# First full version: hand-synchronised fused layer (layernorm, 16-head attention with split float32r operands, gated FFN, residual) driven by one shared step order on five engines

A Trainium2 kernel in raw Bass, reviewed for correctness before it was run.

## The reference

~~~python
import numpy as np
import jax
import jax.numpy as jnp
def _softmax(x, axis=-1):
    return jax.nn.softmax(x, axis=axis)
def _gelu(x):
    return jax.nn.gelu(x, approximate=True)
def _silu(x):
    return jax.nn.silu(x)
def _sigmoid(x):
    return jax.nn.sigmoid(x)
def _layernorm(x, axis=-1, eps=1e-05):
    m = jnp.mean(x, axis=axis, keepdims=True)
    v = jnp.var(x, axis=axis, keepdims=True)
    return (x - m) / jnp.sqrt(v + eps)
def _scatter_add(tgt, idx, src, axis=0):
    return tgt.at[idx].add(src)
def _segment_sum(src, seg, n):
    return jax.ops.segment_sum(src, seg, n)
kernel_name = 'mk_recurrent_d1_jaxref_r8_d03f1b'
def setup_inputs(seed: int=0):
    np.random.seed(seed)
    _w = jnp.asarray
    def _L0_attn_setup():
        import jax, jax.numpy as jnp
        import numpy as np
        B, SQ, H = (2, 256, 256)
        NH = 16
        HN = H // NH
        key = jax.random.key(seed)
        ks = jax.random.split(key, 6)
        query = jax.random.normal(ks[0], (B, SQ, H), dtype=jnp.float32)
        k_in = jax.random.normal(ks[1], (B, SQ, H), dtype=jnp.float32)
        v_in = jax.random.normal(ks[2], (B, SQ, H), dtype=jnp.float32)
        Wqkv = jax.random.normal(ks[3], (3 * H, H), dtype=jnp.float32) * (1.0 / np.sqrt(H))
        Wproj = jax.random.normal(ks[4], (H, H), dtype=jnp.float32) * (1.0 / np.sqrt(H))
        bproj = jnp.zeros((H,), dtype=jnp.float32)
        return {'query': query, 'key': k_in, 'value': v_in, 'Wqkv': Wqkv, 'Wproj': Wproj, 'bproj': bproj}
    _L0_attn_in = _L0_attn_setup()
    def _L0_ffn_setup():
        import jax, jax.numpy as jnp
        import numpy as np
        L, N, E, H, K = (256, 8, 256, 1024, 8)
        key = jax.random.key(seed)
        ks = jax.random.split(key, 6)
        return {'x': jax.random.normal(ks[0], (L, N, E), dtype=jnp.float32), 'proj1': jax.random.normal(ks[1], (H, E), dtype=jnp.float32) * 0.02, 'proj1_bias': jax.random.normal(ks[2], (H,), dtype=jnp.float32) * 0.02, 'proj2': jax.random.normal(ks[3], (E, H), dtype=jnp.float32) * 0.02, 'proj2_bias': jax.random.normal(ks[4], (E,), dtype=jnp.float32) * 0.02, 'gate_w': jax.random.normal(ks[5], (E, K), dtype=jnp.float32)}
    _L0_ffn_in = _L0_ffn_setup()
    _d = {'L0_attn_query': _L0_attn_in['query'], 'L0_attn_key': _L0_attn_in['key'], 'L0_attn_value': _L0_attn_in['value'], 'L0_attn_Wqkv': _L0_attn_in['Wqkv'], 'L0_attn_Wproj': _L0_attn_in['Wproj'], 'L0_attn_bproj': _L0_attn_in['bproj'], 'L0_ffn_proj1': _L0_ffn_in['proj1'], 'L0_ffn_proj1_bias': _L0_ffn_in['proj1_bias'], 'L0_ffn_proj2': _L0_ffn_in['proj2'], 'L0_ffn_proj2_bias': _L0_ffn_in['proj2_bias'], 'L0_ffn_gate_w': _L0_ffn_in['gate_w']}
    _x0 = _d['L0_attn_query']
    _d['L0_attn_query'] = jax.random.normal(jax.random.fold_in(jax.random.key(seed), 1), (4, 256, 256), dtype=_x0.dtype)
    del _x0
    return _d
def reference(L0_attn_query, L0_attn_key, L0_attn_value, L0_attn_Wqkv, L0_attn_Wproj, L0_attn_bproj, L0_ffn_proj1, L0_ffn_proj1_bias, L0_ffn_proj2, L0_ffn_proj2_bias, L0_ffn_gate_w):
    def _L0_attn_ref(query, key, value, Wqkv, Wproj, bproj):
        import jax, jax.numpy as jnp
        import numpy as np
        B, SQ, H = (2, 256, 256)
        NH = 16
        HN = H // NH
        b, sq, h = query.shape
        nh, hn = (NH, HN)
        norm = 1.0 / jnp.sqrt(jnp.asarray(hn, query.dtype))
        x = jnp.transpose(query, (1, 0, 2)).reshape(sq * b, h)
        mixed = x @ Wqkv.T
        mixed = mixed.reshape(sq, b, nh, 3, hn)
        q = mixed[..., 0, :]
        k = mixed[..., 1, :]
        v = mixed[..., 2, :]
        q = q.reshape(sq, b * nh, hn).transpose(1, 0, 2)
        k = k.reshape(sq, b * nh, hn).transpose(1, 0, 2)
        v = v.reshape(sq, b * nh, hn).transpose(1, 0, 2)
        attn = jnp.einsum('gqd,gkd->gqk', q, k) * norm
        attn = jax.nn.softmax(attn, axis=-1)
        ctx = jnp.einsum('gqk,gkd->gqd', attn, v)
        ctx = ctx.reshape(nh, b, sq, hn)
        ctx = jnp.transpose(ctx, (2, 1, 0, 3)).reshape(sq * b, h)
        out = ctx @ Wproj.T + bproj
        out = out.reshape(sq, b, h)
        return jnp.transpose(out, (1, 0, 2))
    def _L0_ffn_ref(x, proj1, proj1_bias, proj2, proj2_bias, gate_w):
        import jax, jax.numpy as jnp
        import numpy as np
        L, N, E, H, K = (256, 8, 256, 1024, 8)
        dst = jnp.argmax(jnp.einsum('lne,ek->lnk', x, gate_w), axis=-1)
        h = jax.nn.gelu(jnp.einsum('lne,he->lnh', x, proj1) + proj1_bias, approximate=False)
        out = jnp.einsum('lnh,eh->lne', h, proj2) + proj2_bias
        del dst
        return out
    x = L0_attn_query
    xn = _layernorm(x, axis=-1)
    s = _L0_attn_ref(xn, L0_attn_key, L0_attn_value, L0_attn_Wqkv, L0_attn_Wproj, L0_attn_bproj)
    g = _silu(_L0_ffn_ref(xn, L0_ffn_proj1, L0_ffn_proj1_bias, L0_ffn_proj2, L0_ffn_proj2_bias, L0_ffn_gate_w))
    x = x + s * g
    return x
_drawn_inputs = setup_inputs
def setup_inputs(seed=0):
    import zlib
    import numpy as np
    out = dict(_drawn_inputs(seed))
    spreads = {'L0_attn_bproj': (0.0, 2.0)}
    factors = {'L0_attn_Wqkv': 6.253,
     'L0_attn_Wproj': 6.218,
     'L0_ffn_proj1': 5.661,
     'L0_ffn_proj1_bias': 8.0,
     'L0_ffn_proj2': 4.859,
     'L0_ffn_proj2_bias': 8.0}
    for name, (base, spread) in spreads.items():
        noise = np.random.default_rng([zlib.crc32(name.encode()), seed]).standard_normal(out[name].shape)
        drawn = base * np.exp(spread * noise) if base else spread * noise
        out[name] = jnp.asarray(drawn.astype(out[name].dtype))
    for name, factor in factors.items():
        out[name] = (out[name] * factor).astype(out[name].dtype)
    return out
~~~

## The kernel

A first version; none has passed the check yet.

The kernel computes `x + attn(ln(x)) * silu(ffn(ln(x)))` for 1024 tokens in one launch, with every semaphore written by hand. QKV, scores and the first FFN layer run as float32r matmuls on hi/lo operand pairs. For scores the three products are stacked in the contraction rows, and two more rows carry the negated row maximum, so the transposed scores can go straight into `Exp`. One `build_order()` list drives PE, ACT and DVE. SBUF is a 205 KiB arena in which dead buffers are overlaid by later ones, and the eight PSUM banks are split into score, general and transpose rings.

~~~python
import concourse.bass as bass
from concourse import mybir
from contextlib import ExitStack
B, SQ, E = 4, 256, 256
NH, HN = 16, 16
F = 1024
P = 128
TOK = B * SQ
TT = TOK // P
HALF = TOK // 2
KC = E // P
FC = F // P
EPS = 1e-5
SCALE = HN ** -0.5
HP = NH // 2
GROUPS = B * 4
STK = 48
STM = STK + 2
VW = HN + 1
def build_order():
    order = [("XT", 0)] + [("QK", 0, i) for i in range(4)] + [("XT", 1)]
    order += [("V", 0, p) for p in range(2)] + [("QK", 1, i) for i in range(4)] + [("V", 1, p) for p in range(2)]
    scores, ffn1 = [("S", n) for n in range(B * HP)], [("F1", n) for n in range(2 * FC)]
    order += ffn1[:3]
    early = 24
    rest = ffn1[3:]
    for n in range(early):
        order.append(scores[n])
        if n % HP == 2 and n > HP:
            order.append(("MT", n // HP - 1))
        if n * len(rest) // early != (n + 1) * len(rest) // early:
            order.append(rest[n * len(rest) // early])
    late = scores[early:]
    parts = [("F2", n) for n in range(16)]
    order += parts[:1]
    parts = parts[1:]
    for g in range(GROUPS):
        order += [("ST", 2 * g), ("ST", 2 * g + 1)]
        if g == 1:
            order.append(("MT", 2))
        order += late[:2]
        late = late[2:]
        if g == 6:
            order.append(("MT", 3))
        if parts and g < 4:
            order += parts[:2]
            parts = parts[2:]
        elif parts:
            order += parts[:1]
            parts = parts[1:]
        if g >= 1:
            order.append(("PV", g - 1))
        if g >= 2:
            order.append(("CT", g - 2))
            order += after_ct(g - 2)
    order += [("PV", GROUPS - 1), ("CT", GROUPS - 2)] + after_ct(GROUPS - 2)
    order += [("CT", GROUPS - 1)] + after_ct(GROUPS - 1)
    return order
def after_ct(g):
    b, j = divmod(g, 4)
    if b == 1:
        return [("BT", 0, j)]
    if b == 3:
        return [("BT", 1, j), ("PJ", j)]
    return []
def layer_kernel(nc, x, wqkv, w1, b1, w2, b2, wp, bp, out):
    f32, f32r = mybir.dt.float32, mybir.dt.float32r
    ALU, ACT, AX = mybir.AluOpType, mybir.ActivationFunctionType, mybir.AxisListType
    order = build_order()
    def steps(*kinds):
        return [s for s in order if s[0] in kinds]
    ctx = ExitStack()
    with ctx:
        def sem(name):
            return ctx.enter_context(nc.semaphore(name))
        slab = 205 * 256
        arena = ctx.enter_context(nc.sbuf_tensor("arena", [P, slab], f32))
        base = nc.sbuf_base - slab * 4
        used = [0]
        def at(name, shape, dtype, where=None):
            size = 4
            for n in shape[1:]:
                size *= n
            if where is None:
                where = used[0]
                used[0] += (size + 31) // 32 * 32
                assert used[0] <= slab * 4, (name, used[0])
            return nc.alloc_sbuf_tensor_at(name, shape, dtype, offset=base + where)
        KB = 1024
        hT_at = used[0]
        hT = at("hT", [P, FC, TOK], f32)
        xs = at("xs", [P, TT, E], f32, hT_at + 8 * KB)
        wqkv_raw = at("wqkv_raw", [P, KC, 3 * E], f32, hT_at + 16 * KB)
        w1_raw = at("w1_raw", [P, KC, F], f32, hT_at + 22 * KB)
        stage_at = used[0]
        stage = at("stage", [P, 2, 4, 2, HALF], f32r)
        PT = at("PT", [P, 4, 2, 2, SQ], f32, stage_at)
        ctxn = at("ctxn", [P, 4, 2, E], f32, stage_at + 16 * KB)
        ctxT = at("ctxT", [P, KC, 4, SQ], f32, stage_at + 24 * KB)
        qs = at("qs", [P, HP, TOK], f32r)
        ks = at("ks", [P, HP, TOK], f32r)
        xTh_at = used[0]
        xTh = at("xTh", [P, KC, TOK], f32r)
        xTl_at = used[0]
        xTl = at("xTl", [P, KC, TOK], f32r)
        xb = at("xb", [P, TT, E], f32, xTh_at)
        fin = at("fin", [P, 2, 2, E], f32, xTl_at)
        bg = at("bg", [P, 2, E], f32, xTl_at + 4 * KB)
        w1h = at("w1h", [P, KC, F], f32r)
        w1l = at("w1l", [P, KC, F], f32r)
        w2s = at("w2s", [P, FC, E], f32)
        wps = at("wps", [P, KC, E], f32)
        wq_at = used[0]
        wqh = at("wqh", [P, KC, 3 * E], f32r)
        wql = at("wql", [P, KC, 3 * E], f32r)
        gate = at("gate", [P, TT, E], f32, wq_at)
        yh = at("yh", [P, 2, E], f32, wq_at + 8 * KB)
        th = at("th", [P, 2, E], f32, wq_at + 10 * KB)
        VA = at("VA", [P, TT, NH, VW], f32)
        ident = at("ident", [P, P], f32)
        ones = at("ones", [2, TOK], f32)
        cd = at("cd", [P, 2, SQ], f32)
        b1s = at("b1s", [P, FC], f32)
        b2s = at("b2s", [P, E], f32)
        b2h = at("b2h", [P, E], f32)
        bps = at("bps", [P, E], f32)
        stats = at("stats", [P, TT, 6], f32)
        mv = at("mv", [P, TT, 2], f32)
        veps = at("veps", [P, TT], f32)
        mhalf = at("mhalf", [P, TT], f32)
        rstd = at("rstd", [P, TT], f32)
        negm = at("negm", [P, B, 2, 2, HP], f32)
        mm = at("mm", [2 * HP * 2, B, 2, P], f32r)
        rc = at("rc", [P, 2, 2, 4], f32)
        SC = ctx.enter_context(nc.psum_tensor("SC", [P, 2, 2, 2, SQ], f32))
        G = ctx.enter_context(nc.psum_tensor("G", [P, 3, HALF], f32))
        T = ctx.enter_context(nc.psum_tensor("T", [P, HALF], f32))
        PV = G[:, 2, 0:SQ]
        x_in = [sem(f"x_in{i}") for i in range(4)]
        wqkv_in, w1_in, w2_in, wp_in, bias_in = (sem(n) for n in ("wqkv_in", "w1_in", "w2_in", "wp_in", "bias_in"))
        x_again = sem("x_again")
        stored = [sem(f"stored{j}") for j in range(4)]
        ident_set, ident_ready, ones_ready, va_ones, mhalf_set = (
            sem(n) for n in ("ident_set", "ident_ready", "ones_ready", "va_ones", "mhalf_set"))
        wqkv_hi, wqkv_lo, w1_hi, w1_lo = (sem(n) for n in ("wqkv_hi", "wqkv_lo", "w1_hi", "w1_lo"))
        stats_done, mv_done, veps_done, rstd_done, xn_done = (
            sem(n) for n in ("stats_done", "mv_done", "veps_done", "rstd_done", "xn_done"))
        xt_made, xt_hi, xt_lo = sem("xt_made"), sem("xt_hi"), sem("xt_lo")
        qk_made, qk_hi, qk_lo = sem("qk_made"), sem("qk_hi"), sem("qk_lo")
        v_made, v_out, f1_made, gelu_done = sem("v_made"), sem("v_out"), sem("f1_made"), sem("gelu_done")
        stacked = [sem(f"stacked{h}") for h in range(2)]
        ones_rows = sem("ones_rows")
        s_made, max_done, st_made, exp_done = sem("s_made"), sem("max_done"), sem("st_made"), sem("exp_done")
        mt_made, m_hi, m_lo = sem("mt_made"), sem("m_hi"), sem("m_lo")
        m_rows = [sem(f"m_rows{b}") for b in range(B)]
        pv_made, cd_out, ct_made, rc_done, norm_done = (
            sem(n) for n in ("pv_made", "cd_out", "ct_made", "rc_done", "norm_done"))
        bt_made, bt_out = sem("bt_made"), sem("bt_out")
        f2_made, b2_half, yh_done, th_done, gate_done, bg_done, xb_done = (
            sem(n) for n in ("f2_made", "b2_half", "yh_done", "th_done", "gate_done", "bg_done", "xb_done"))
        pj_made, gated, fin_done = sem("pj_made"), sem("gated"), sem("fin_done")
        count = {}
        def nth(kind):
            count[kind] = count.get(kind, 0) + 1
            return count[kind]
        g_uses, g_free = [], []
        for s in steps("XT", "QK", "V", "F1"):
            for part in range(2 if s[0] == "XT" else 1):
                g_uses.append((s, part))
                g_free.append(({"XT": xt_lo, "QK": qk_lo, "V": v_out, "F1": gelu_done}[s[0]], nth("G" + s[0])))
        g_bank = {use: n % 3 for n, use in enumerate(g_uses)}
        sc_uses = steps("S", "ST")
        sc_free = [({"S": max_done, "ST": exp_done}[s[0]], s[1] + 1) for s in sc_uses]
        sc_slot = {s: n % 2 for n, s in enumerate(sc_uses)}
        t_uses = steps("MT", "CT", "BT")
        t_free = [({"MT": m_lo, "CT": norm_done, "BT": bt_out}[s[0]], nth("T" + s[0])) for s in t_uses]
        bt_index = {s: n for n, s in enumerate(steps("BT"))}
        def wait_free(eng, uses, free, use, ring):
            n = uses.index(use)
            if n >= ring:
                eng.wait_ge(*free[n - ring])
        block = ctx.enter_context(nc.Block())
        @block.sync
        def _(sp):
            x_t = x.rearrange("(t p) e -> p t e", p=P)
            for i in range(4):
                sp.dma_start(xs[:, 2 * i:2 * i + 2, :], x_t[:, 2 * i:2 * i + 2, :]).then_inc(x_in[i], 16)
            sp.dma_start(w2s[:], w2).then_inc(w2_in, 16)
            sp.dma_start(wps[:], wp).then_inc(wp_in, 16)
            sp.wait_ge(ones_ready, 1)
            for par in range(2):
                sp.dma_start(ks[64 * par + STK:64 * par + STM, :, :].bitcast(f32),
                             ones[0:2, None, :].to_broadcast([2, HP, TOK])).then_inc(ones_rows, 16)
            for h in range(2):
                cols = slice(h * HALF, (h + 1) * HALF)
                for i in range(4):
                    stack, parts = (qs, (0, 0, 1)) if i < 2 else (ks, (0, 1, 0))
                    sp.wait_ge(qk_hi, 4 * h + i + 1)
                    sp.wait_ge(qk_lo, 4 * h + i + 1)
                    for n, part in enumerate(parts):
                        row = 64 * (i % 2) + HN * n
                        sp.dma_start(stack[row:row + HN, :, cols].bitcast(f32),
                                     stage[:, h, i, part, :].bitcast(f32)).then_inc(stacked[h], 16)
            for b in range(B):
                sp.wait_ge(m_hi, b + 1)
                sp.wait_ge(m_lo, b + 1)
                for qt in range(2):
                    for part in range(2):
                        c = b * SQ + qt * P
                        sp.dma_start(qs[STK + part:P:64, :, c:c + P].bitcast(f32),
                                     mm[qt * NH:(qt + 1) * NH, b, part, :].bitcast(f32)).then_inc(m_rows[b], 16)
            sp.wait_ge(f1_made, 2 * FC)
            sp.dma_start(xb[:], x_t).then_inc(x_again, 16)
            for j in range(4):
                sp.wait_ge(fin_done, j + 1)
                sp.dma_start(out.rearrange("(t p) e -> p t e", p=P)[:, 2 * j:2 * j + 2, :],
                             fin[:, j % 2, :, :]).then_inc(stored[j], 16)
            for j in range(4):
                sp.wait_ge(stored[j], 16)
        @block.gpsimd
        def _(pool):
            nc.gpsimd.memset(mhalf[:], -0.5).then_inc(mhalf_set, 1)
            nc.gpsimd.memset(ident[:], 0.0).then_inc(ident_set, 1)
            pool.wait_ge(ident_set, 1)
            nc.gpsimd.affine_select(out=ident[:], in_=ident[:], compare_op=ALU.not_equal, fill=1.0, base=0,
                                    pattern=[[-1, P]], channel_multiplier=1).then_inc(ident_ready, 1)
            nc.gpsimd.memset(ones[:], 1.0).then_inc(ones_ready, 1)
            pool.wait_ge(mhalf_set, 1)
            for h in range(2):
                pool.wait_ge(veps_done, h + 1)
                nc.gpsimd.tensor_tensor(rstd[:, 4 * h:4 * h + 4], veps[:, 4 * h:4 * h + 4],
                                        mhalf[:, 4 * h:4 * h + 4], ALU.pow).then_inc(rstd_done, 1)
            nc.gpsimd.memset(VA[:, :, :, HN:VW], 1.0).then_inc(va_ones, 1)
            for kc in range(KC):
                pool.wait_ge(w1_hi, kc + 1)
                nc.gpsimd.tensor_tensor(w1l[:, kc, :], w1_raw[:, kc, :], w1h[:, kc, :].bitcast(f32),
                                        ALU.subtract).then_inc(w1_lo, 1)
            pool.wait_ge(x_again, 16)
            pool.wait_ge(bias_in, 48)
            for b in range(B):
                pool.wait_ge(gate_done, b + 1)
                if b >= 1:
                    pool.wait_ge(xb_done, b)
                nc.gpsimd.tensor_tensor(bg[:], gate[:, 2 * b:2 * b + 2, :],
                                        bps[:, None, :].to_broadcast([P, 2, E]), ALU.mult).then_inc(bg_done, 1)
                pool.wait_ge(bg_done, b + 1)
                nc.gpsimd.tensor_tensor(xb[:, 2 * b:2 * b + 2, :], xb[:, 2 * b:2 * b + 2, :], bg[:],
                                        ALU.add).then_inc(xb_done, 1)
        @block.scalar
        def _(act):
            act.dma_start(wqkv_raw[:], wqkv).then_inc(wqkv_in, 16)
            act.dma_start(w1_raw[:], w1).then_inc(w1_in, 16)
            act.dma_start(b1s[:], b1).then_inc(bias_in, 16)
            act.dma_start(b2s[:], b2.to_broadcast([P, E])).then_inc(bias_in, 16)
            act.dma_start(bps[:], bp.to_broadcast([P, E])).then_inc(bias_in, 16)
            act.wait_ge(wqkv_in, 16)
            for kc in range(KC):
                nc.scalar.activation(wqh[:, kc, :], wqkv_raw[:, kc, :], ACT.Copy).then_inc(wqkv_hi, 1)
            n_xt = n_qk = n_v = n_f1 = n_mt = n_bt = n_f2 = 0
            for s in order:
                if s[0] == "XT":
                    h = s[1]
                    for kc in range(KC):
                        act.wait_ge(xt_made, n_xt + 1)
                        nc.scalar.activation(xTh[:, kc, h * HALF:(h + 1) * HALF], G[:, g_bank[s, kc], :],
                                             ACT.Copy).then_inc(xt_hi, 1)
                        n_xt += 1
                elif s[0] == "QK":
                    h, i = s[1:]
                    act.wait_ge(qk_made, n_qk + 1)
                    nc.scalar.activation(stage[:, h, i, 0, :], G[:, g_bank[s, 0], :], ACT.Copy,
                                         scale=SCALE if i < 2 else 1.0).then_inc(qk_hi, 1)
                    n_qk += 1
                    if n_qk == 4:
                        act.wait_ge(w1_in, 16)
                        for kc in range(KC):
                            nc.scalar.activation(w1h[:, kc, :], w1_raw[:, kc, :], ACT.Copy).then_inc(w1_hi, 1)
                elif s[0] == "V":
                    h, p = s[1:]
                    act.wait_ge(v_made, n_v + 1)
                    tt = 4 * h + 2 * p
                    nc.scalar.activation(VA[:, tt:tt + 2, :, 0:HN],
                                         G[:, g_bank[s, 0], :].rearrange("p (t n d) -> p t n d", t=2, d=HN),
                                         ACT.Copy).then_inc(v_out, 1)
                    n_v += 1
                elif s[0] == "F1":
                    h, f = divmod(s[1], FC)
                    if n_f1 == 0:
                        act.wait_ge(bias_in, 48)
                        act.wait_ge(w1_lo, 2)
                        act.wait_ge(xn_done, TT)
                    act.wait_ge(f1_made, n_f1 + 1)
                    nc.scalar.activation(hT[:, f, h * HALF:(h + 1) * HALF], G[:, g_bank[s, 0], :], ACT.Gelu,
                                         bias=b1s[:, f:f + 1]).then_inc(gelu_done, 1)
                    n_f1 += 1
                elif s[0] == "MT":
                    act.wait_ge(mt_made, n_mt + 1)
                    nc.scalar.activation(mm[:, s[1], 0, :], T[0:2 * HP * 2, 0:P], ACT.Copy).then_inc(m_hi, 1)
                    n_mt += 1
                elif s[0] == "ST":
                    w = s[1]
                    act.wait_ge(st_made, w + 1)
                    if w < 4:
                        act.wait_ge(stacked[0], 192)
                    if w >= 4:
                        act.wait_ge(pv_made, (w - 4) // 2 + 1)
                    nc.scalar.activation(PT[:, w % 4], SC[:, sc_slot[s]], ACT.Exp).then_inc(exp_done, 1)
                elif s[0] == "F2" and s[1] % 4 == 3:
                    act.wait_ge(yh_done, n_f2 + 1)
                    if n_f2 >= 1:
                        act.wait_ge(gate_done, n_f2)
                    nc.scalar.activation(th[:], yh[:], ACT.Tanh).then_inc(th_done, 1)
                    n_f2 += 1
                elif s[0] == "BT":
                    kc, j = s[1:]
                    act.wait_ge(bt_made, n_bt + 1)
                    nc.scalar.activation(ctxT[:, kc, j, :], T[:, 0:SQ], ACT.Copy).then_inc(bt_out, 1)
                    n_bt += 1
        @block.vector
        def _(dve):
            def norm_stats(h):
                for t in range(4 * h, 4 * h + 4):
                    if t % 2 == 0:
                        dve.wait_ge(x_in[t // 2], 16)
                    nc.vector.bn_stats(stats[:, t, :], xs[:, t, :]).then_inc(stats_done, 1)
                for t in range(4 * h, 4 * h + 4):
                    dve.wait_ge(stats_done, t + 1)
                    nc.vector.bn_aggr(mv[:, t, :], stats[:, t, :]).then_inc(mv_done, 1)
                dve.wait_ge(mv_done, 4 * h + 4)
                nc.vector.tensor_scalar_add(veps[:, 4 * h:4 * h + 4], mv[:, 4 * h:4 * h + 4, 1],
                                            EPS).then_inc(veps_done, 1)
            def norm_apply(h):
                dve.wait_ge(rstd_done, h + 1)
                for t in range(4 * h, 4 * h + 4):
                    nc.vector.tensor_scalar(xs[:, t, :], xs[:, t, :], mv[:, t, 0:1], rstd[:, t:t + 1],
                                            ALU.subtract, ALU.mult).then_inc(xn_done, 1)
            norm_stats(0)
            for kc in range(KC):
                dve.wait_ge(wqkv_hi, kc + 1)
                nc.vector.tensor_tensor(wql[:, kc, :], wqkv_raw[:, kc, :], wqh[:, kc, :].bitcast(f32),
                                        ALU.subtract).then_inc(wqkv_lo, 1)
            norm_apply(0)
            norm_stats(1)
            norm_apply(1)
            n_xt = n_qk = n_mt = n_f2 = 0
            for s in order:
                if s[0] == "XT":
                    h = s[1]
                    for kc in range(KC):
                        dve.wait_ge(xt_hi, n_xt + 1)
                        cols = slice(h * HALF, (h + 1) * HALF)
                        nc.vector.tensor_tensor(xTl[:, kc, cols], G[:, g_bank[s, kc], :],
                                                xTh[:, kc, cols].bitcast(f32), ALU.subtract).then_inc(xt_lo, 1)
                        n_xt += 1
                elif s[0] == "QK":
                    h, i = s[1:]
                    dve.wait_ge(qk_hi, n_qk + 1)
                    nc.vector.scalar_tensor_tensor(stage[:, h, i, 1, :], G[:, g_bank[s, 0], :],
                                                   SCALE if i < 2 else 1.0, stage[:, h, i, 0, :].bitcast(f32),
                                                   ALU.mult, ALU.subtract).then_inc(qk_lo, 1)
                    n_qk += 1
                elif s[0] == "S":
                    b, hp = divmod(s[1], HP)
                    dve.wait_ge(s_made, s[1] + 1)
                    nc.vector.tensor_reduce(negm[:, b, :, :, hp].rearrange("p q a -> p a q"), SC[:, sc_slot[s]], axis=AX.X, op=ALU.max,
                                            negate=True).then_inc(max_done, 1)
                elif s[0] == "MT":
                    dve.wait_ge(m_hi, n_mt + 1)
                    nc.vector.tensor_tensor(mm[:, s[1], 1, :], T[0:2 * HP * 2, 0:P],
                                            mm[:, s[1], 0, :].bitcast(f32), ALU.subtract).then_inc(m_lo, 1)
                    n_mt += 1
                elif s[0] == "PV":
                    g = s[1]
                    dve.wait_ge(pv_made, g + 1)
                    if g >= 2:
                        dve.wait_ge(ct_made, g - 1)
                    nc.vector.tensor_copy(cd[:, g % 2, :], PV).then_inc(cd_out, 1)
                elif s[0] == "CT":
                    g = s[1]
                    b, j = divmod(g, 4)
                    tv = T[:, 0:2 * P].rearrange("p (q m r) -> p q m r", q=2, r=32)
                    dve.wait_ge(ct_made, g + 1)
                    if g >= 2:
                        dve.wait_ge(norm_done, g - 1)
                    if g == 0:
                        dve.wait_ge(stacked[1], 192)
                    nc.vector.reciprocal(rc[:, g % 2], tv[:, :, :, HN]).then_inc(rc_done, 1)
                    dve.wait_ge(rc_done, g + 1)
                    cols = slice(4 * HN * b, 4 * HN * (b + 1))
                    nc.vector.tensor_tensor(ctxn[:, j, :, cols].rearrange("p q (m d) -> p q m d", d=HN),
                                            tv[:, :, :, 0:HN],
                                            rc[:, g % 2, :, :, None].to_broadcast([P, 2, 4, HN]),
                                            ALU.mult).then_inc(norm_done, 1)
                elif s[0] == "F2" and s[1] == 0:
                    dve.wait_ge(bias_in, 48)
                    nc.vector.tensor_scalar(b2h[:], b2s[:], 0.5, None, ALU.mult).then_inc(b2_half, 1)
                    dve.wait_ge(b2_half, 1)
                elif s[0] == "F2" and s[1] % 4 == 3:
                    dve.wait_ge(f2_made, n_f2 + 1)
                    if n_f2 >= 1:
                        dve.wait_ge(gate_done, n_f2)
                    if n_f2 == 0:
                        dve.wait_ge(v_made, 4)
                    nc.vector.scalar_tensor_tensor(yh[:], G[:, n_f2 % 2, :].rearrange("p (t e) -> p t e", t=2), 0.5,
                                                   b2h[:, None, :].to_broadcast([P, 2, E]),
                                                   ALU.mult, ALU.add).then_inc(yh_done, 1)
                    dve.wait_ge(yh_done, n_f2 + 1)
                    dve.wait_ge(th_done, n_f2 + 1)
                    nc.vector.scalar_tensor_tensor(gate[:, 2 * n_f2:2 * n_f2 + 2, :], th[:], 1.0, yh[:],
                                                   ALU.add, ALU.mult).then_inc(gate_done, 1)
                    n_f2 += 1
                elif s[0] == "PJ":
                    j = s[1]
                    dve.wait_ge(pj_made, j + 1)
                    dve.wait_ge(gate_done, j + 1)
                    dve.wait_ge(xb_done, j + 1)
                    if j >= 2:
                        dve.wait_ge(stored[j - 2], 16)
                    dst = fin[:, j % 2, :, :]
                    nc.vector.tensor_tensor(dst, G[:, j % 2, :].rearrange("p (t e) -> p t e", t=2),
                                            gate[:, 2 * j:2 * j + 2, :], ALU.mult).then_inc(gated, 1)
                    dve.wait_ge(gated, j + 1)
                    nc.vector.tensor_tensor(dst, dst, xb[:, 2 * j:2 * j + 2, :], ALU.add).then_inc(fin_done, 1)
        @block.tensor
        def _(pe):
            def product(dst, lhs, rhs, chunks):
                n, last = 0, None
                for kc in range(chunks):
                    for a, b in ((0, 0), (0, 1), (1, 0)):
                        last = nc.tensor.matmul(dst, lhs(kc, a), rhs(kc, b), start=(n == 0), stop=(n == 3 * chunks - 1))
                        n += 1
                return last
            pe.wait_ge(ident_ready, 1)
            n_f2 = 0
            for s in order:
                if s[0] == "XT":
                    h = s[1]
                    pe.wait_ge(xn_done, 4 * h + 4)
                    for kc in range(KC):
                        wait_free(pe, g_uses, g_free, (s, kc), 3)
                        for t in range(4):
                            last = nc.tensor.transpose(G[:, g_bank[s, kc], t * P:(t + 1) * P],
                                                       xs[:, 4 * h + t, kc * P:(kc + 1) * P], ident[:])
                        last.then_inc(xt_made, 1)
                elif s[0] == "QK":
                    h, i = s[1:]
                    pe.wait_ge(xt_lo, 2 * h + 2)
                    pe.wait_ge(wqkv_lo, 2)
                    wait_free(pe, g_uses, g_free, (s, 0), 3)
                    product(G[:, g_bank[s, 0], :],
                            lambda kc, a: (wqh, wql)[a][:, kc, i * P:(i + 1) * P],
                            lambda kc, a: (xTh, xTl)[a][:, kc, h * HALF:(h + 1) * HALF], KC).then_inc(qk_made, 1)
                elif s[0] == "V":
                    h, p = s[1:]
                    wait_free(pe, g_uses, g_free, (s, 0), 3)
                    for t in range(2):
                        c = (4 * h + 2 * p + t) * P
                        last = product(G[:, g_bank[s, 0], t * E:(t + 1) * E],
                                       lambda kc, a: (xTh, xTl)[a][:, kc, c:c + P],
                                       lambda kc, a: (wqh, wql)[a][:, kc, 2 * E:3 * E], KC)
                    last.then_inc(v_made, 1)
                elif s[0] == "F1":
                    h, f = divmod(s[1], FC)
                    pe.wait_ge(w1_lo, 2)
                    wait_free(pe, g_uses, g_free, (s, 0), 3)
                    product(G[:, g_bank[s, 0], :],
                            lambda kc, a: (w1h, w1l)[a][:, kc, f * P:(f + 1) * P],
                            lambda kc, a: (xTh, xTl)[a][:, kc, h * HALF:(h + 1) * HALF], KC).then_inc(f1_made, 1)
                elif s[0] == "S":
                    b, hp = divmod(s[1], HP)
                    if hp == 0:
                        pe.wait_ge(stacked[b // 2], 192)
                    wait_free(pe, sc_uses, sc_free, s, 2)
                    for qt in range(2):
                        for par in range(2):
                            rows = slice(64 * par, 64 * par + STK)
                            c = b * SQ + qt * P
                            last = nc.tensor.matmul(SC[:, sc_slot[s], par, qt, :], qs[rows, hp, c:c + P],
                                                    ks[rows, hp, b * SQ:(b + 1) * SQ], start=True, stop=True)
                    last.then_inc(s_made, 1)
                elif s[0] == "MT":
                    b = s[1]
                    pe.wait_ge(max_done, HP * (b + 1))
                    wait_free(pe, t_uses, t_free, s, 1)
                    nc.tensor.transpose(T[0:2 * HP * 2, 0:P], negm[:, b].rearrange("p q a h -> p (q a h)"),
                                        ident[:]).then_inc(mt_made, 1)
                elif s[0] == "ST":
                    b, hp = divmod(s[1], HP)
                    if hp == 0:
                        pe.wait_ge(m_rows[b], 64)
                        pe.wait_ge(ones_rows, 32)
                    wait_free(pe, sc_uses, sc_free, s, 2)
                    for kt in range(2):
                        for par in range(2):
                            rows = slice(64 * par, 64 * par + STM)
                            c = b * SQ + kt * P
                            last = nc.tensor.matmul(SC[:, sc_slot[s], par, kt, :], ks[rows, hp, c:c + P],
                                                    qs[rows, hp, b * SQ:(b + 1) * SQ], start=True, stop=True)
                    last.then_inc(st_made, 1)
                elif s[0] == "F2":
                    b, part = divmod(s[1], 4)
                    if part == 0:
                        pe.wait_ge(w2_in, 16)
                        if b == 0:
                            pe.wait_ge(gelu_done, 2 * FC)
                        if b >= 2:
                            pe.wait_ge(yh_done, b - 1)
                    t, k0 = part // 2, (part % 2) * (FC // 2)
                    for fc in range(k0, k0 + FC // 2):
                        c = (2 * b + t) * P
                        last = nc.tensor.matmul(G[:, b % 2, t * E:(t + 1) * E], hT[:, fc, c:c + P], w2s[:, fc, :],
                                                start=(fc == 0), stop=(fc == FC - 1))
                    if part == 3:
                        last.then_inc(f2_made, 1)
                elif s[0] == "PV":
                    g = s[1]
                    b, j = divmod(g, 4)
                    pe.wait_ge(exp_done, 2 * g + 2)
                    if g == 0:
                        pe.wait_ge(v_out, 4)
                        pe.wait_ge(va_ones, 1)
                        pe.wait_ge(gelu_done, 2 * FC)
                    if g >= 1:
                        pe.wait_ge(cd_out, g)
                    for kt in range(2):
                        for m in range(4):
                            w = 2 * g + m // 2
                            last = nc.tensor.matmul(PV[32 * m:32 * m + VW, :], VA[:, 2 * b + kt, 4 * j + m, :],
                                                    PT[:, w % 4, m % 2, kt, :], start=(kt == 0), stop=(kt == 1))
                    last.then_inc(pv_made, 1)
                elif s[0] == "CT":
                    g = s[1]
                    pe.wait_ge(cd_out, g + 1)
                    wait_free(pe, t_uses, t_free, s, 1)
                    for qt in range(2):
                        last = nc.tensor.transpose(T[:, qt * P:(qt + 1) * P], cd[:, g % 2, qt * P:(qt + 1) * P], ident[:])
                    last.then_inc(ct_made, 1)
                elif s[0] == "BT":
                    kc, j = s[1:]
                    pe.wait_ge(norm_done, 4 * (2 * kc + 1) + j + 1)
                    wait_free(pe, t_uses, t_free, s, 1)
                    for qt in range(2):
                        last = nc.tensor.transpose(T[:, qt * P:(qt + 1) * P], ctxn[:, j, qt, kc * P:(kc + 1) * P], ident[:])
                    last.then_inc(bt_made, 1)
                elif s[0] == "PJ":
                    j = s[1]
                    pe.wait_ge(bt_out, bt_index[("BT", 1, j)] + 1)
                    pe.wait_ge(wp_in, 16)
                    if j < 2:
                        pe.wait_ge(yh_done, 3 + j)
                    else:
                        pe.wait_ge(gated, j - 1)
                    for qt in range(2):
                        for kc in range(KC):
                            last = nc.tensor.matmul(G[:, j % 2, qt * E:(qt + 1) * E], ctxT[:, kc, j, qt * P:(qt + 1) * P],
                                                    wps[:, kc, :], start=(kc == 0), stop=(kc == KC - 1))
                    last.then_inc(pj_made, 1)
def kernel(**inputs):
    import numpy as np
    import concourse.bacc as bacc
    from concourse.bass_utils import run_bass_kernel_spmd
    a = {n: np.asarray(v) for n, v in inputs.items()}
    x = a["L0_attn_query"].reshape(TOK, E)
    w = a["L0_attn_Wqkv"].reshape(2, 2, 4, 3, HN, E)
    qk = w[:, :, :, 0:2].transpose(3, 1, 4, 2, 0, 5).reshape(2 * E, E)
    v = w[:, :, :, 2].transpose(2, 0, 1, 3, 4).reshape(E, E)
    def chunks(wt):
        return np.ascontiguousarray(wt.reshape(-1, P, wt.shape[1]).transpose(1, 0, 2))
    arrays = {
        "x": x,
        "wqkv": chunks(np.concatenate([qk, v]).T),
        "w1": chunks(a["L0_ffn_proj1"].T),
        "b1": np.ascontiguousarray(a["L0_ffn_proj1_bias"].reshape(FC, P).T),
        "w2": chunks(a["L0_ffn_proj2"].T),
        "b2": a["L0_ffn_proj2_bias"].reshape(1, E),
        "wp": chunks(a["L0_attn_Wproj"].T),
        "bp": a["L0_attn_bproj"].reshape(1, E),
    }
    nc = bacc.Bacc("TRN2", target_bir_lowering=False, num_devices=1)
    f32 = mybir.dt.float32
    args = [nc.dram_tensor(n, v.shape, f32, kind="ExternalInput").ap() for n, v in arrays.items()]
    out = nc.dram_tensor("out", (TOK, E), f32, kind="ExternalOutput").ap()
    layer_kernel(nc, *args, out)
    r = run_bass_kernel_spmd(nc, [arrays], core_ids=[0])
    return r.results[0]["out"].reshape(B, SQ, E)
~~~

## The check

The check is the build for the chip, then a run in the instruction-level simulator with its race detector on. The run must end, and the outputs must be finite and agree with the reference within bounds. The ways it can end:

A. it passes
B. a data race: two accesses to the same memory (SBUF, PSUM or DRAM) that nothing orders, a PSUM bank conflict among them
C. a semaphore race: a wait that different increments can meet, or an increment or clear that is not ordered with a wait and can change what the wait sees
D. deadlock or hang: instructions wait on each other for ever, whether the build finds the cycle, the simulator stops, or the run times out
E. NaN or inf turns up in an output or on the way
F. wrong values: finite, but they differ from the reference by more than the check allows
G. a read of memory that was never written or still holds another tile's data, or an access out of bounds
H. the build refuses the kernel: no space, an operand or instruction that the hardware rules do not allow, or a check of the builder such as low-precision accumulation
I. the chip stops the program with an error

## The review, before the run

**Space.** The arena sums to about 204.94 KiB of 205, under the roughly 208 KiB usable. `SC`, `G` and `T` take 4+3+1 banks.

**Overlays.**
- `hT` covers `xs`, `wqkv_raw` and `w1_raw`. Before the first Gelu, ACT waits `w1_lo` 2, `xn_done` 8 and `f1_made`. PE reached that F1 only after both XT steps and `wqkv_lo` 2. Safe.
- `PT` covers stage half 0: `stacked[0]` 192 = 12 DMAs × 16. `ctxn` covers half 1: `stacked[1]` 192 at `g == 0`. `ctxT` follows through `norm_done` and `bt_made`.
- `xb` over `xTh` loads after `f1_made` 16. `bg` follows `x_again`, and `fin` comes later still.
- `gate`, `yh` and `th` over `wqh`/`wql` wait `v_made` 4, the last reader.

**PSUM rings.**
- `G` has 32 uses on three banks. Each waits for the final reader of use n-3: `xt_lo`, `qk_lo`, `v_out` or `gelu_done`. The lo step follows the hi step, so ACT and DVE never share a bank.
- F2 and PJ use banks 0 and 1, guarded by `gelu_done` 16, `yh_done` b-1, `yh_done` 3+j and `gated` j-1. PV uses bank 2, guarded by `gelu_done` 16 and `cd_out` g.
- `SC` keeps each row tile (`par`) in its own bank, so the two 64-row tiles never write one bank.
- `T` is a ring of one over `m_lo`, `norm_done` and `bt_out`, counted in order.

**Accumulation groups.** V, F2 and PJ finish one column group before starting the next in the same bank. PV opens four groups, but in four quadrants (`PV[32 * m:32 * m + VW, :]`). By the Trainium skill's PSUM page the cleared zone is per bank and quadrant, so `start` at m=1 does not touch m=0.

**Unwritten rows.** PV writes 17 of each 32 partitions, yet `tensor_copy(cd[:, g % 2, :], PV)` reads all 128. Earlier F1 matmuls filled bank 2 completely, so those rows are stale but finite. After the transpose they land in `r` 17–31, which nothing reads.

**Deadlock.** PE, ACT and DVE walk the same list.
- ACT at ST `w` needs PV `(w-4)//2`, placed one iteration earlier.
- MT 0–3 precede the first ST of their batch.
- SP issues all stacking DMAs before waiting for `m_hi`. The `xb` load follows MT 3 (g=6), well before PJ 0 (g=14).
- No wait exceeds its total: `norm_done` 16, `exp_done` 32, `bt_out` 8, `m_rows` 64, `ones_rows` 32, `bias_in` 48.

**Semaphores.** Shared DMA semaphores are waited only at their full total; the rest have one in-order producer.

**Same-engine hazards.** `stats`, `mv`, `b2h`, `yh`, `rc`, `bg` and the in-place `dst` add each have a wait.

**Indices.** The reference's reshape sends batch b, head n to output batch n%4, column block 4b+n//4. The host permutation gives V index 4j+m and QK partition d*8+(2j+a1). That matches the DMA to `[16, 8, 512]`, `PT[:, w % 4, m % 2, kt, :]` and `cols`. `negm` flattens to q*16+a*8+h, as the `qs[STK + part:P:64, ...]` load expects.

**Numerics.** Only lo·lo is dropped. S and ST use the same products, so exponents stay near or below zero. `(tanh(y/2)+1)*y/2` is silu, and Gelu is the exact form.

**Least trust.** The SBUF-to-SBUF DMAs into `qs` and `ks` come first. Source and destination shapes differ (`[128, 512]` into `[16, 8, 512]`), one destination steps 64 partitions, and float32r bytes move under `bitcast(f32)`. Bytes and order are right: dim 0 carries the partitions, and the bitcast avoids a cast, which the skill's DMA page allows only from GpSimd. A builder could still object to the shapes, or to float32r operands whose last writer is an f32 DMA. Second is the unordered pair of the Pool memset of `VA[:, :, :, HN:VW]` and ACT's writes of `0:HN`. These are byte-disjoint, so only a coarse race detector would complain.

Chances: A 0.60, B 0.09, C 0.02, D 0.04, E 0.03, F 0.07, G 0.03, H 0.11, I 0.01.

Forecast: A

## The result

The version passed the check.

## Why

One run is shown, and it passed: the build accepted the kernel, the race detector raised nothing, and the output stayed within bounds. No run with a part left out is shown, so the reasons below come from the code.

**The `G` ring.** Each use in `g_uses` from the fourth on waits, through `wait_free(pe, g_uses, g_free, (s, 0), 3)` or its `(s, kc)` form, for the last reader three uses back. For QK that is `qk_lo`, which DVE raises after `dve.wait_ge(qk_hi, n_qk + 1)`. ACT and DVE therefore read the bank one after the other. With `qk_hi` in `g_free`, PE could have overwritten the bank while DVE was still subtracting (not run).

**PV's single bank.** For PV 1 to 4 and 10 to 13, PE's `pe.wait_ge(cd_out, g)` alone holds PV g back from the copy of PV g-1. For PV 5 to 9, 14 and 15, PE has already waited at MT 3 or at a BT for a `norm_done` that follows that copy in DVE's order. When PE reaches PV g, the latest CT it has passed is g-2, which needed only `cd_out` g-1. Where the wait stands alone, one count less would have let a matmul and a DVE read meet in one bank (not run).

**The `SC` and `T` rings.** `SC` has two slots of two banks each, freed by `max_done` or `exp_done`. `T` has one slot, freed by `m_lo`, `norm_done` or `bt_out`. Both use lists come from the same `order` that PE walks, so the counts follow issue order.

**Overlays.** Several guards are doubled. ACT waits `stacked[0]` 192 before `PT` covers stage half 0, but PE already waited for it before S 0, which precedes ST 0. Likewise `st_made` for `w >= 4` comes after the PV that ACT names in `pv_made`, because PE issues that PV one loop iteration earlier. The shared order carries much of the safety, and these explicit waits restate it.

**DMA totals.** `stacked[h]` gets 4 × 3 transfers of 16, which is 192. `m_rows[b]` gets 2 × 2, which is 64. `ones_rows` gets 2, which is 32. Each is waited for only at its full total. A wait of 48 on `m_rows` could have let ST read rows 48 and 49 before the last piece landed (not run).

**Stale PSUM rows.** PV writes 17 of every 32 partitions, and `tensor_copy(cd[:, g % 2, :], PV)` reads all 128. Bank 2 had been filled across all partitions by earlier uses of the ring, so the other rows hold finite numbers. Given to a bank never written in full, PV would have exposed never-written rows to the copy (not run).

**Head order.** Split the head as n = 8·a0 + 4·a1 + a2. The host puts Q and K at `par` = a1 and `hp` = 2·a2 + a0, and V at 4·a2 + 2·a0 + a1. In PV, `w = 2 * g + m // 2` and `m % 2` give a2 = j, a0 = m // 2 and a1 = m % 2, so V index `4 * j + m` meets its own `PT`. The reference sends this head to output batch n % 4 = j and column block 4b + n // 4 = 4b + m. `ctxn[:, j, :, cols]` writes exactly there. Swapping a0 and a1 on the host for V only would have paired wrong heads with finite results (not run).

**Softmax.** S and ST use the same three stacked products, and rows 48 and 49 add the negated maximum in two parts. Exponents therefore stay near or below zero.

**Not settled.** The run does not show the margin of error, which of the doubled waits could be dropped, or how much the hi/lo split was needed.

## On a chip

The loads of `mm` into `qs[STK + part:P:64, :, c:c + P]` step 64 partitions in dim 0; the Trainium skill's page "DMA: Bandwidth & Descriptors" says the DGE takes the partition from dim 0, but gives no measurement of such a step. The simulator pass also does not show how closely the chip's float32r rounding and its `Exp`, `Tanh` and `Gelu` tables match the simulator's; nothing shown settles that.

## The review in hindsight

The forecast was right. What decided it was working each ring back to its final reader, "`xt_lo`, `qk_lo`, `v_out` or `gelu_done`", and comparing every DMA semaphore with its full total. The stale PV rows were also closed properly, by asking who had last filled bank 2 instead of stopping at the partial write.

The two places given least trust were the DMAs with differing shapes under `bitcast(f32)` and the byte-disjoint writes to `VA`. The build and the race detector accepted both.

Three flaws are real. "Gelu is the exact form" was stated without support; the run shows only that the output computed with `ACT.Gelu` stays within the bounds. The overlay section also credits the explicit wait `stacked[0]` 192 without saying that `st_made` already implies it. It therefore does not separate the waits that stand alone, like `cd_out` before PV 1, from those that only repeat PE's order. The index line uses `a1` without defining it, which makes that check hard to repeat; in the split used above the QK partition is d*8+(2j+a0), and a1 picks `par`.

## What to carry to other kernels

When several engines walk one shared step list, check each reused PSUM bank against its last reader, and count which wait is the only one that orders it. Wait for a semaphore shared by several DMAs in flight together only at their full total, and recount that total from the loops. When a copy reads more partitions than the matmul wrote, find out who last filled the rest.
